# A change to a kernel

A Trainium2 kernel in raw Bass. Each change is traced through the code before it is run; then its result is given, and at the end why.

## The inputs

From the reference program:

~~~python
kernel_name = 'mk_seq_preln_d2_jaxref_r4_7e42b8'
~~~

The reference program's inputs, by name, type and shape:

~~~text
L0_attn_x: float32 [8, 1024, 256]
L0_attn_w_qkv: float32 [256, 768]
L0_attn_w_out: float32 [256, 256]
L0_ffn_proj: float32 [256, 16]
L0_ffn_C1: float32 [16, 128]
L0_ffn_Win1: float32 [257, 128]
L0_ffn_Wout1: float32 [1024, 128]
L0_ffn_C2: float32 [16, 128]
L0_ffn_Win2: float32 [1025, 128]
L0_ffn_Wout2: float32 [256, 128]
L1_attn_Wq_down: float32 [256, 1024]
L1_attn_Wk_down: float32 [256, 1024]
L1_attn_Wv_down: float32 [256, 1024]
L1_attn_Wq_up_c: float32 [64, 8]
L1_attn_Wq_up_e: float32 [64, 8]
L1_attn_Wk_up_c: float32 [64, 8]
L1_attn_Wk_up_e: float32 [64, 8]
L1_attn_Wv_up: float32 [64, 16]
L1_attn_Wc: float32 [256, 256]
L1_ffn_Ws1: float32 [256, 128]
L1_ffn_Ws2: float32 [128, 256]
L1_ffn_W1: float32 [8, 256, 128]
L1_ffn_W2: float32 [8, 128, 256]
L1_ffn_Wr: float32 [256, 8]
~~~

## The kernel

This version passes the check below. Parts that the changes do not touch are left out, as marked.

~~~python
import concourse.bass as bass
from concourse import mybir
from concourse.alu_op_type import AluOpType as ALU
from contextlib import ExitStack
F32 = mybir.dt.float32
BF16 = mybir.dt.bfloat16
ACT = mybir.ActivationFunctionType
AX = mybir.AxisListType
P = 128
BANK = 512
LN_EPS = 1e-5
NEG = -1.0e30
LOWEST = -3.0e38
B, T, D = 8, 1024, 256
H = 16
DH = D // H
TT = T // P
KD = D // P
NC = T // BANK
TPC = TT // NC
L = 64
E0, R, O = 16, 128, 1024
OC = O // P
NE, FE = 8, 128
# ... lines 25 to 32 left out
ROWS = ROWS_S + NP
STACK_DMAS = 6
NBUF = 3
# ... lines 36 to 42 stand in the diff
SPREAD = 1.0
WEIGHT_LOADS = 15
FOLD_LOADS = 3 + 2 + 10
SETUP_COPIES = (11, 10)
PACK_S, PACK_T = True, True
BANKS = (0, 1, 2, 3, 4, 6, 7)
SETUP_BANKS = 5
# ... lines 50 to 55 stand in the diff
    return max(P * j, BANK * c), BANK * (c + 1)
def key_tiles(c):
    return range(TPC * (c + 1))
# ... lines 59 to 75 left out
def normalisation(n, b, c):
    return [([("rstd", n, b, c)], "+xn"), ([("norm", n, b, c, 0)], ""), ([("norm", n, b, c, 1)], ""),
            ([("xt", n, b, c, 0)], ""), ([("xt", n, b, c, 1)], "-xn")]
def projection(b, l, c):
    steps = normalisation(2 * l, b, c)
    for m in range(2):
        for w in range(2):
            steps += [([("qk_", b, l, c, m, w)], "" if m or w else "+scratch"), ([("qk", b, l, c, m, w)], "")]
    old = values_before(b, l, c)
    if old:
        steps.append(("after", ("pv", UNIT[old[0], old[1], NG - 1, old[2]], TT - 1)))
    for tp in range(TPC // 2):
        steps += [([("v_", b, l, c, tp)], ""), ([("v", b, l, c, tp)], "")]
    return steps + [("after", ("p2", b, l, c, 1, 0)), ("after", ("p2", b, l, c, 1, 1)), ([], "-scratch")]
def splits(b, l, c, w):
    steps = []
    for m in range(2):
        steps.append(("after", ("qk", b, l, c, m, w)))
        steps += [([(kind, b, l, c, m, w)], "") for kind in (("rot", "add", "p0") if l else ()) + ("rest", "p1", "p2")]
    return steps
def attended(b, l, c):
    steps = [([("yt", b, l, c, 0)], ""), ([("yt", b, l, c, 1)], "")]
    for tp in range(TPC // 2):
        steps += [([("ao_", b, l, c, tp)], ""), ([("ao", b, l, c, tp)], "")]
# ... lines 100 to 109 stand in the diff
    for tp in range(TPC // 2):
        steps.append(([("fo", b, c, tp)], "-scratch" if tp else ""))
# ... lines 112 to 118 stand in the diff
    before = [("after", ("out", n // NC, n % NC))] if n >= 0 else []
    return before + [([("load", b, c)], ""), ([("stat", b, c)], "")]
TIMES = {
    "most": (0.0, ("DVE", 0.19)), "mx": (0.0, ("POOL", 1.15)),
    "load": (0.0, ("SP", 6.0)), "stat": (0.0, ("DVE", 2.2)), "rstd": (0.0, ("POOL", 1.35)), "norm": (0.0, ("ACT", 0.8)),
    "xt": (0.44, ("ACT", 0.6)), "yt": (0.44, ("ACT", 0.6)), "qk_": (0.86,), "qk": (0.86, ("ACT", 0.9)),
# ... lines 125 to 141 stand in the diff
            for p, width in score_parts(i) for h in range(0, HG, packed(width))]
def packed(width):
    return {P: 4, 2 * P: 2}.get(width, 1) if PACK_S else 1
# ... lines 145 to 150 left out
def windows():
    out = [([], [], loaded(0, 0) + loaded(0, 1) + projection(0, 0, 0)), ([(0, 0, 0)], [], projection(0, 0, 1))]
    for b in range(B):
        more = b + 1 < B
        ahead = loaded(b + 1, 0) + projection(b + 1, 0, 0) if more else []
        second = (loaded(b + 1, 1) + projection(b + 1, 0, 1) if more else []) + [("after", ("fo", b, 1, 1))] + projection(b, 1, 1)
        first = [("after", ("fo", b, 0, 1))] + projection(b, 1, 0)
        if b:
            out.append(([(b, 0, 1)], attended(b, 0, 0) + attended(b - 1, 1, 0) + first_ffn(b, 0) + second_ffn(b - 1, 0), []))
            out.append(([(b - 1, 1, 1)], attended(b, 0, 1) + first_ffn(b, 1), first + ahead))
            out.append(([(b, 1, 0)] + ([(b + 1, 0, 0)] if more else []), attended(b - 1, 1, 1) + second_ffn(b - 1, 1), second))
        else:
            out.append(([(0, 0, 1)], attended(0, 0, 0) + first_ffn(0, 0), ahead + first))
            out.append(([(0, 1, 0), (1, 0, 0)], attended(0, 0, 1) + first_ffn(0, 1), second))
    out.append(([(B - 1, 1, 1)], attended(B - 1, 1, 0) + second_ffn(B - 1, 0), []))
    out.append(([], attended(B - 1, 1, 1) + second_ffn(B - 1, 1), []))
    return out
class Plan:
    def __init__(self):
        self.order, self.at = [], {}
        self.pe, self.busy = 0.0, {"ACT": 0.0, "DVE": 0.0, "POOL": 0.0, "SP": 0.0}
        self.chains, self.ready, self.locks = [[] for _ in range(5)], [0.0] * 5, {}
        self.free, self.used, self.place = [0.0 if b >= SETUP_BANKS else NEVER for b in BANKS], [0] * len(BANKS), {}
        self.ring, self.st, self.stepped, self.steps, self.pvs, self.held = [], [], 0, {}, [], []
        self.parts, self.rows, self.out, self.moving = {}, {}, {}, 0.0
        self.s_unit, self.s_items, self.waiting, self.outputs, self.s_first, self.loads = 0, score_items(0), [], [], {}, {}
        self.done, self.open, self.next_load = {}, [0, 0], 0
    def put(self, item, end):
        self.order.append(item)
        self.at[item] = end
# ... lines 181 to 202 left out
        for item in step[0]:
# ... lines 204 to 218 left out
    def give(self, n):
        items, lock = self.chains[n].pop(0)
        through = self.ready[n]
        start = self.ready[n]
        spent = 0.0
        for item in items:
# ... lines 225 to 246 left out
            if item[0] == "mx":
                self.waiting.append((item[1], time + MARGIN))
# ... lines 249 to 282 left out
    def score(self):
        item = self.s_items.pop(0)
        u, i, h, p = item[1:]
        width = dict(score_parts(i))[p]
# ... lines 287 to 327 left out
        self.steps[u, j] = end
# ... lines 329 to 342 left out
        if any(item not in self.at for item in values):
# ... lines 344 to 383 left out
def program_order():
# ... lines 385 to 402 left out
    while main or todo or any(plan.chains) or plan.held or plan.outputs:
# ... lines 404 to 444 left out
        if plan.waiting:
            choices.append((max(plan.waiting[0][1], plan.ring_time()), RANK['mt'], plan.max_rows, ()))
        if plan.outputs and plan.may_normalise(plan.outputs[0][0]):
            choices.append((max(plan.outputs[0][1], plan.ring_time()), RANK['nm'], plan.normalise, ()))
        for n in range(2, 5):
            if plan.head(n):
                choices.append((plan.chain_time(n), 9, "wait", ()))
        if plan.may_load(plan.next_load):
            choices.append((max(plan.parts[key] for key in needed(plan.next_load)), 9, "wait", ()))
        for n in range(2):
            time = plan.chain_time(n)
            if time is not None and not takes_time(plan.head(n)):
                choices.append((time, 9, "wait", ()))
# ... lines 458 to 510 left out
    for item in ORDER:
        if item[0] in kinds:
# ... lines 513 to 528 left out
for _kind, *_key in ORDER:
# ... lines 530 to 533 left out
    elif _kind == "fo" and _key[2] == TPC // 2 - 1:
        VAR[2, _key[0], _key[1]] = len(VAR)
ENT = ordinals("epow")
MT = ordinals("mt")
MOST = ordinals("most")
KEEP = ordinals("keep")
UP = ordinals("up")
# ... lines 541 to 549 left out
def turned_slot(key):
    return 1 if key[0] == "xt" and key[1] in (0, 2) else 0
def plan_transposed():
    before, kept, readers, last = {}, {}, {}, {}
    for item in ORDER:
        kind = item[0]
        if kind in ("xt", "yt") and item[4] == 0:
            key = item[:4]
            old = last.get(turned_slot(key))
            if old:
                before[key], kept[key] = readers[old], old
# ... lines 561 to 569 stand in the diff
    return before, kept
T_BEFORE, T_KEPT = plan_transposed()
def x_slot(b, c):
# ... lines 573 to 577 left out
def transformer_kernel(nc, x_d, w_qkv_d, w_out_d, proj_d, c1_d, win1_d, wout1_d, c2_d, win2_d, wout2_d,
                       wqd_d, wkd_d, wvd_d, wquc_d, wque_d, wkuc_d, wkue_d, wvu_d, wc_d,
                       ws1_d, ws2_d, w1_d, w2_d, wr_d, cos_d, sin_d, kidx_d, out_d):
    ctx = ExitStack()
    with ctx:
        def sb(name, shape, dt=F32):
            return ctx.enter_context(nc.sbuf_tensor(name, shape, dt))
# ... lines 585 to 587 left out
        turned = sb("turned", [P, 2, KD, BANK])
        scratch = sb("scratch", [P, 8, BANK])
# ... lines 590 to 606 left out
        shift = sb("shift", [P, 4 * NC, TPC])
        minus = sb("minus", [P, 4 * NC, TPC])
        neg_half = sb("neg_half", [P, TPC])
# ... lines 610 to 624 stand in the diff
        sin = sb("sin", [P, T])
        ident = sb("ident", [P, P])
        ident_b = sb("ident_b", [P, P], BF16)
        mask_b = sb("mask_b", [P, BANK], BF16)
        kidx = sb("kidx", [P, 2, E0])
# ... lines 630 to 638 stand in the diff
        flag = sb("flag", [1, 1])
        flag_i = sb("flag_i", [1, 1], mybir.dt.int32)
# ... lines 641 to 647 stand in the diff
        z2 = scratch[:, 7]
        flat = probs[:].rearrange("p a h t -> p (a h t)")
        down = flat[:, 0:3 * KD * H * L].rearrange("p (w k n) -> p w k n", w=3, k=KD)
        dT = flat[:, 3 * KD * H * L:].rearrange("p (i d) -> p i d", d=D)
        early = scratch[:, 4:8].rearrange("p a n -> p (a n)")
        wo1_s = early[:, 0:O].rearrange("p (o r) -> p o r", r=R)
        wo2_s = early[:, O:O + KD * R].rearrange("p (o r) -> p o r", r=R)
        up = early[:, O + KD * R:O + KD * R + 3 * 2 * DH].rearrange("p (w n) -> p w n", w=3)
# ... lines 656 to 659 left out
        kept_d = nc.dram_tensor("kept", [B, NC, P, KD, BANK], F32)
# ... lines 661 to 701 left out
        a_ready = sem("a_ready")
# ... lines 703 to 710 left out
        dve_chain = sem("dve_chain")
# ... lines 712 to 720 left out
        def written(eng, key):
            b, n = PLACE[key]
            eng.wait_ge(full[b], n + 1)
        def arrived(eng, key):
            written(eng, key)
            return t_bank[PLACE[key][0]]
        def read_out(key):
            return drained[PLACE[key][0]]
        def in_sbuf(eng, key):
            b, n = PLACE[key]
            eng.wait_ge(drained[b], n + 1)
# ... lines 732 to 742 left out
        def _(sp):
# ... lines 744 to 763 left out
            def load_stack(u):
# ... lines 765 to 768 left out
                if u >= NBUF:
                    written(sp, last_transposed(u - NBUF, key_tiles(UNITS[u - NBUF][3])[-1]))
                loaded, i, n = stk_loaded[u % NBUF], u % NBUF, BANK * (c + 1)
                heads = slice(HG * g, HG * (g + 1))
                q = q_d[b][l][heads, :, :, BANK * c:BANK * (c + 1)]
                for r in range(2):
                    rows = slice(ROWS_T * r, ROWS_T * (r + 1))
# ... lines 776 to 781 left out
            def load_max(u):
                in_sbuf(sp, ("mt", u))
                sp.dma_start(stk_q[ROWS_S:ROWS, u % NBUF], mT[:]).then_inc(m_loaded, 16)
            def keep(b, c):
                for kd in range(KD):
                    in_sbuf(sp, ("xt", 3, b, c, kd))
                sp.dma_start(kept_d[b, c], turned[:, turned_slot(("xt", 3))]).then_inc(kept, 16)
            def store_x(b, c):
                in_sbuf(sp, ("down", b, c, 1))
# ... lines 791 to 794 left out
            for w, d in enumerate((wqd_d, wkd_d, wvd_d)):
                sp.dma_start(down[:, w], d.rearrange("(k p) n -> p k n", p=P)).then_inc(fold_loaded, 16)
# ... lines 797 to 800 left out
            for odd in range(2):
                part = up[L * odd:L * (odd + 1), :, DH * odd:DH * (odd + 1)]
                sp.dma_start(part[:, 0, 0:hd], wquc_d).then_inc(fold_loaded, 16)
                sp.dma_start(part[:, 0, hd:DH], wque_d).then_inc(fold_loaded, 16)
                sp.dma_start(part[:, 1, 0:hd], wkuc_d).then_inc(fold_loaded, 16)
                sp.dma_start(part[:, 1, hd:DH], wkue_d).then_inc(fold_loaded, 16)
# ... lines 807 to 820 stand in the diff
            assert len(weights) == WEIGHT_LOADS
            late = [weights]
            def load_weights():
                for dst, src in late[0]:
                    sp.dma_start(dst, src).then_inc(w_loaded, 16)
            for kind, *key in ORDER:
# ... lines 827 to 837 left out
                elif kind == "keep":
                    keep(*key)
# ... lines 840 to 847 left out
            with sp.If(routed > 0):
# ... lines 849 to 851 left out
                for n in range(NC * B):
# ... lines 853 to 855 left out
                    sp.wait_ge(g_add, NE * (n + 1))
# ... lines 857 to 859 left out
        def _(pe):
            def claim(key):
                b, n = PLACE[key]
                if n:
                    pe.wait_ge(drained[b], n)
                return t_bank[b], full[b]
            def tile(key):
                b = PLACE[key][0]
                return t_bank[b], full[b]
            def xT(n, b, c, kd):
                return turned[:, turned_slot(("xt", n)), kd, :]
            def need_xT(n, b, c):
                for kd in range(KD):
                    in_sbuf(pe, ("xt", n, b, c, kd))
# ... lines 874 to 905 left out
            def score(u, i, h, p):
                c, slot = UNITS[u][3], u % NBUF
                width = dict(score_parts(i))[p]
# ... lines 909 to 926 left out
            def scores_t(u, j, h):
# ... lines 928 to 932 left out
                cols, width = slice(a - BANK * c, z - BANK * c), z - a
                for k in range(packed_t(j, c)):
                    ins = pe.matmul(out[:, width * k:width * (k + 1)], stk_k[0:ROWS, slot, h + k, P * j:P * (j + 1)],
                                    stk_q[0:ROWS, slot, h + k, cols], start=True, stop=True)
                ins.then_inc(done, 1)
            def weigh_values(u, j):
# ... lines 939 to 941 left out
                else:
                    in_sbuf(pe, last_transposed(u, j))
                if j == 0 and u:
                    pe.wait_ge(o_drained, u)
                if g == 0 and j % TPC == 0:
                    for tp in range(TPC // 2):
                        in_sbuf(pe, ("v", b, l, j // TPC, tp))
                a, z = query_range(j, c)
                cols, v = slice(a - BANK * c, z - BANK * c), v_slot(b, l, j // TPC)
# ... lines 951 to 954 left out
            def normalise(u):
                out, done = claim(("nm", u))
                pe.wait_ge(o_drained, u + 1)
                for i in range(TPC):
                    ins = pe.transpose(out[:, P * i:P * (i + 1)], oT[:, u % 2, P * i:P * (i + 1)], ident[:])
                ins.then_inc(done, 1)
            def transposed_y(b, l, c, kd):
                in_sbuf(pe, ("nm", LAST_UNIT[b, l, c]))
                pt, done = claim(("yt", b, l, c, kd))
                for i in range(TPC):
                    ins = pe.transpose(pt[:, P * i:P * (i + 1)], y[:, PASS[b, l, c] % 2, i, P * kd:P * (kd + 1)], ident[:])
                ins.then_inc(done, 1)
            def project_y(i, b, l, c, tp):
                key = ("ao", b, l, c, tp)
                if i == 0:
                    for kd in range(KD):
                        in_sbuf(pe, ("yt", b, l, c, kd))
                    claim(key)
                pt, done = tile(key)
                yT = turned[:, turned_slot(("yt", b))]
# ... lines 975 to 1001 stand in the diff
                    claim(key)
                pt, done = tile(key)
                ins = pe.matmul(pt, w[:, kd, :], xT(n, b, c, kd), start=kd == 0, stop=kd == KD - 1)
                if kd == KD - 1:
                    ins.then_inc(done, 1)
            def hidden(b, c, o):
                if o == 0:
                    in_sbuf(pe, ("h1", b, c))
                pt, done = claim(("hid", b, c, o))
                pe.matmul(pt, wout1T[:, P * o:P * (o + 1)], z1, start=True, stop=True).then_inc(done, 1)
            def second_product(b, c, k):
                in_sbuf(pe, ("hid", b, c, k))
                acc, done = claim(("z", b, c)) if k == 0 else tile(("z", b, c))
                pe.matmul(acc, win2[:, k, :], hsb[k % 3], start=k == 0, stop=k == OC - 1)\
                    .then_inc(h_used if k < OC - 1 else done, 1)
            def last_product(b, c, tp):
                in_sbuf(pe, ("z", b, c))
                pt, done = claim(("fo", b, c, tp))
                for i in range(2):
                    ins = by_token(pt, lambda kd: z2, lambda kd: wout2T[:], i, 2 * tp + i, 1)
                ins.then_inc(done, 1)
            def expert_down(b, c, tp):
                in_sbuf(pe, ("up", b, c))
                pt, done = claim(("down", b, c, tp))
                for i in range(2):
                    ins = by_token(pt, lambda kd: hq[:], lambda kd: ws2[:], i, 2 * tp + i, 1)
                ins.then_inc(done, 1)
            def largest_gate():
                pe.wait_ge(gap_ready, NC * B + 1)
                pt, done = claim(("flag",))
                pe.transpose(pt[0:1, 0:P], gtop[:], ident[:]).then_inc(done, 1)
            def fold():
# ... lines 1034 to 1043 left out
                for w in range(3):
# ... lines 1045 to 1061 left out
                    for kd in range(KD):
                        for a in range(2):
                            ins = pe.transpose(pt[:, D * kd + P * a:D * kd + P * (a + 1)], wT[:, a, P * kd:P * (kd + 1)], ident[:])
                    ins.then_inc(w_full, 1)
                for a in range(2):
                    pt = setup_bank()
                    for i in range(4):
                        ins = pe.transpose(pt[:, P * i:P * (i + 1)], wo1_s[:, 4 * a + i, :], ident[:])
                    ins.then_inc(w_full, 1)
                pt = setup_bank()
                for i in range(KD):
                    ins = pe.transpose(pt[:, P * i:P * (i + 1)], wo2_s[:, i, :], ident[:])
# ... lines 1074 to 1078 left out
            for item in ORDER:
                kind, *key = item
                if kind == "xt":
                    transposed_x(*key)
                elif kind in ("qk_", "qk"):
                    project_qk(kind == "qk", *key)
                elif kind in ("v_", "v"):
# ... lines 1086 to 1097 left out
                    normalise(*key)
                elif kind == "yt":
                    transposed_y(*key)
# ... lines 1101 to 1108 stand in the diff
                    gates(*key)
                elif kind in ("h1_", "h1"):
                    wide_product(kind == "h1", ("h1", *key), 1, *key, win1)
                elif kind == "hid":
                    hidden(*key)
                elif kind == "z":
# ... lines 1115 to 1122 stand in the diff
                    expert_down(*key)
                elif kind == "flag":
                    largest_gate()
# ... lines 1126 to 1128 left out
            with pe.If(routed > 0):
                pe.wait_ge(main_done, 3)
                pe.wait_ge(g_loaded, 32)
                for q, (b, c, e) in enumerate(ROUTED):
# ... lines 1133 to 1136 left out
                    for kd in range(KD):
                        ins = pe.matmul(bank[2], g_w1[:, e, kd, :], turned[:, 0, kd, :], start=kd == 0, stop=kd == KD - 1)
# ... lines 1139 to 1142 left out
                    for t in range(TPC):
                        ins = by_token(bank[t // 2], lambda kd: hq[:], lambda kd: g_w2[:, e, :], t % 2, t, 1)
                    ins.then_inc(g_down, 1)
        @block.scalar
        def _(act):
            def copy_turned(item):
                key, kd = item[:4], item[4]
                if kd == 0 and key in T_BEFORE:
                    b, n = PLACE[T_BEFORE[key]]
                    act.wait_ge(full[b], n + 1)
                    if T_KEPT[key][:2] == ("xt", 3):
                        act.wait_ge(kept, 16 * (KEEP["keep", T_KEPT[key][2], T_KEPT[key][3]] + 1))
                pt = arrived(act, item)
                act.activation(turned[:, turned_slot(key), kd, :], pt, ACT.Copy).then_inc(read_out(item), 1)
            normed = []
            def normalised(n, b, c, a):
                i, src = NC * n + c, x[:, x_slot(b, c)]
                if a == 0:
                    act.wait_ge(ln_rstd, LN["rstd", n, b, c] + 1)
                    if normed:
                        bk, k = PLACE["xt", *normed[-1], KD - 1]
# ... lines 1164 to 1169 left out
            def copy_q(item):
# ... lines 1171 to 1177 left out
                pt = arrived(act, item)
                if l == 0:
                    if o >= PRING:
                        parts_in_dram(act, o - PRING)
                    act.activation(parts[:, o % PRING, 0], pt, ACT.Copy).then_inc(part0_ready, 1)
                act.activation(qf[o % QRING], pt, ACT.Copy).then_inc(read_out(item), 1)
            def part0(*key):
# ... lines 1185 to 1188 left out
                act.activation(parts[:, o % PRING, 0], qf[o % QRING], ACT.Copy).then_inc(part0_ready, 1)
            def part1(*key):
                o = PROJ["qk", *key]
                act.wait_ge(rest_ready, REST["rest", *key] + 1)
                act.activation(parts[:, o % PRING, 1], qf[o % QRING], ACT.Copy).then_inc(part1_ready, 1)
            def copy_v(item):
# ... lines 1195 to 1200 left out
                pt = arrived(act, item)
                act.activation(vaug[:, v_slot(b, l, c), 2 * tp:2 * tp + 2, :, 0:DH],
                               pt.rearrange("p (t h d) -> p t h d", t=2, h=H), ACT.Copy).then_inc(read_out(item), 1)
            def exponentials(u, j, h):
# ... lines 1205 to 1208 left out
                cols = slice(a - BANK * c, z - BANK * c)
                k = packed_t(j, c)
                src = arrived(act, ("st", u, j, h))[:, 0:k * (z - a)].rearrange("q (k w) -> q k w", k=k)
                act.activation(probs[:, step % PBUF, h:h + k, cols], src, ACT.Exp, scale=SCALE)\
                    .then_inc(read_out(("st", u, j, h)), 1)
            def copy_o(u):
                act.wait_ge(pv_done, PV["pv", u, key_tiles(UNITS[u][3])[-1]] + 1)
# ... lines 1216 to 1221 stand in the diff
                    act.wait_ge(h_used, (OC - 1) * ENT["epow", b, c] + o - 2)
                act.activation(hsb[o % 3], arrived(act, item), ACT.Gelu).then_inc(read_out(item), 1)
            def fold():
                units = [0]
                def copy(dst, n=BANK):
# ... lines 1227 to 1234 left out
                    act.activation(dst, src, ACT.Copy).then_inc(w_drained[0], 1)
# ... lines 1236 to 1245 left out
            for item in ORDER:
# ... lines 1247 to 1249 left out
                elif kind in ("xt", "yt"):
# ... lines 1251 to 1259 left out
                elif kind == "p1":
                    part1(*key)
                elif kind == "st":
# ... lines 1263 to 1273 stand in the diff
                elif kind == "hid":
                    gelu(item)
                elif kind == "fo":
                    last_fo[0] = item
                elif kind == "gate":
                    act.wait_ge(gap_ready, UP["up", *key] + 1)
                    act.activation(zsm[:, 1, :], zsm[:, 0, :], ACT.Exp).then_inc(egap_ready, 1)
                elif kind == "up":
# ... lines 1282 to 1284 left out
                    pt = arrived(act, item)
# ... lines 1286 to 1297 left out
        def _(pool):
# ... lines 1299 to 1304 left out
            done(pool.memset(ident[:], 0.0))
            done(pool.affine_select(out=ident[:], in_=ident[:], compare_op=ALU.not_equal, fill=1.0, base=0,
# ... lines 1307 to 1317 left out
            def inverse_root(n, b, c):
# ... lines 1319 to 1322 left out
                pool.tensor_tensor(shift[:, i], minus[:, i], rstd[:, i], ALU.mult).then_inc(ln_rstd, 1)
            def times_cos(*key):
# ... lines 1325 to 1332 left out
                pool.tensor_tensor(qc[w], qf[o % QRING], cos[:, cols], ALU.mult).then_inc(cos_ready, 1)
# ... lines 1334 to 1372 left out
            for kind, *key in ORDER:
# ... lines 1374 to 1387 left out
                elif kind == "epow":
                    pool.wait_ge(ent_var, ENT["epow", *key] + 1)
                    pool.tensor_tensor(zsm[:, 2, :], zsm[:, 1, :], neg_half[:], ALU.pow).then_inc(ent_rstd, 1)
                elif kind == "eroot":
                    pool.wait_ge(delta_ready, ENT["epow", *key] + 1)
                    pool.tensor_tensor(zsm[:, 5, :], zsm[:, 4, :], half[:], ALU.pow).then_inc(root_ready, 1)
        @block.vector
        def _(dve):
# ... lines 1396 to 1415 left out
            def swap_pairs(*key):
# ... lines 1417 to 1425 left out
                dve.tensor_tensor(qs[w], qs[w], sin[:, BANK * key[2]:BANK * (key[2] + 1)], ALU.mult).then_inc(sin_ready, 1)
            def maximum(u, i, h, p):
# ... lines 1428 to 1430 left out
                width = dict(score_parts(i))[p]
                k = packed(width)
                tile, most = arrived(dve, item)[:, 0:k * width], mx[:, u % 2, h:h + k, i - TPC * c, p]
                if BANK * p + width == P * (i + 1) and k == 1:
                    dve.tensor_tensor_reduce(tile, tile, mask_b[:, BANK - width:BANK], 1.0, LOWEST, ALU.add, ALU.max, most)\
                        .then_inc(read_out(item), 1)
                else:
                    dve.tensor_reduce(most, tile.rearrange("q (k w) -> q k w", k=k), AX.X, ALU.max)\
                        .then_inc(read_out(item), 1)
            def greater(u):
                in_sbuf(dve, score_items(u)[-1])
                dve.tensor_tensor(mx[:, u % 2, :, :, 1], mx[:, u % 2, :, :, 0], mx[:, u % 2, :, :, 1], ALU.max).then_inc(most_ready, 1)
            def max_rows(u):
                pt = arrived(dve, ("mt", u))
                if MT["mt", u]:
                    dve.wait_ge(m_loaded, 16 * MT["mt", u])
                dve.tensor_copy(mT[:], pt[0:NP * HG, 0:BANK // 2].bitcast(BF16)).then_inc(read_out(("mt", u)), 1)
            def normalise(u):
                b, l, g, c = UNITS[u]
                k = PASS[b, l, c]
                if g == 0 and k >= 2:
                    bk, t = PLACE["yt", *PASSES[k - 2], KD - 1]
                    dve.wait_ge(full[bk], t + 1)
                if u:
                    in_sbuf(dve, ("nm", u - 1))
                src = arrived(dve, ("nm", u)).rearrange("q (t h v) -> q t h v", t=TPC, h=HG)
# ... lines 1457 to 1459 left out
                dve.tensor_tensor(dst, src[:, :, :, 0:DH], w, ALU.mult).then_inc(read_out(("nm", u)), 1)
            def add_to_x(item, b, c, tp):
                pt = arrived(dve, item)
                tiles = x[:, x_slot(b, c), 2 * tp:2 * tp + 2, :]
                dve.tensor_tensor(tiles, pt.rearrange("p (t d) -> p t d", t=2), tiles, ALU.add).then_inc(read_out(item), 1)
            def residual(item, n, b, c, tp):
                add_to_x(item, b, c, tp)
                in_sbuf(dve, item)
                statistics(n, c, x[:, x_slot(b, c)], range(2 * tp, 2 * tp + 2))
            def wide(v):
                return v.rearrange("p (t a) -> p t a", a=1).broadcast_to([P, TPC, E0])
            def every(v):
                return v.rearrange("p (a k) -> p a k", a=1).broadcast_to([P, TPC, E0])
            zs, zq = cum[:, 0, 0:TPC, :], cum[:, 0, TPC:2 * TPC, :]
# ... lines 1474 to 1480 stand in the diff
                in_sbuf(dve, item)
                link(dve.tensor_tensor(zt[:], zc[:], zc[:], ALU.mult))
                link(dve.tensor_reduce(zsm[:, 1, :], zt[:], AX.X, ALU.add))
                dve.tensor_scalar(zsm[:, 1, :], zsm[:, 1, :], 1.0 / E0, LN_EPS, ALU.mult, ALU.add).then_inc(ent_var, 1)
            def entmax(b, c, part):
                n = ENT["epow", b, c]
                if part == 1:
                    dve.wait_ge(ent_rstd, n + 1)
                    link(dve.scalar_tensor_tensor(zc[:], zc[:], 0.5, wide(zsm[:, 2, :]), ALU.mult, ALU.mult))
                    link(dve.tensor_reduce(zsm[:, 0, :], zc[:], AX.X, ALU.max))
                    link(dve.tensor_tensor(zc[:], zc[:], wide(zsm[:, 0, :]), ALU.subtract))
                elif part == 2:
                    for t in range(TPC):
                        ins = dve.max(zs[:, t, 0:8], zc[:, t, :])
                    link(ins)
                    for t in range(TPC):
                        ins = dve.match_replace(zt[:, t, :], zs[:, t, 0:8], zc[:, t, :], LOWEST)
# ... lines 1498 to 1501 left out
                elif part == 3:
                    link(dve.tensor_tensor(zq, zs, zs, ALU.mult))
                    a = cum[:, 0]
                    for r, s in enumerate((1, 2)):
                        z = cum[:, 1 + r % 2]
                        dve.tensor_copy(z[:, :, 0:s], a[:, :, 0:s])
                        link(dve.tensor_tensor(z[:, :, s:E0], a[:, :, s:E0], a[:, :, 0:E0 - s], ALU.add))
                        a = z
                elif part == 4:
                    a = cum[:, 2]
                    for r, s in enumerate((4, 8)):
                        z = cum[:, 1 + r % 2]
                        dve.tensor_copy(z[:, :, 0:s], a[:, :, 0:s])
                        link(dve.tensor_tensor(z[:, :, s:E0], a[:, :, s:E0], a[:, :, 0:E0 - s], ALU.add))
                        a = z
                    inv = kidx[:, 1, :].rearrange("p (a k) -> p a k", a=1).broadcast_to([P, 2 * TPC, E0])
                    link(dve.tensor_tensor(cum[:, 1], a, inv, ALU.mult))
                    link(dve.tensor_tensor(zt[:], mean, mean, ALU.mult))
                    link(dve.tensor_tensor(zt[:], zt[:], square, ALU.subtract))
                    link(dve.tensor_tensor(zt[:], zt[:], one_k, ALU.add))
                elif part == 5:
                    link(dve.tensor_scalar(zt[:], zt[:], 1e-34, None, ALU.max))
                    link(dve.tensor_tensor(zw[:], mean, zs, ALU.subtract))
                    link(dve.scalar_tensor_tensor(zw[:], zw[:], 0.0, zw[:], ALU.max, ALU.mult))
# ... lines 1526 to 1528 left out
                    link(dve.tensor_tensor(zt[:], zw[:], zt[:], ALU.mult))
                    dve.tensor_reduce(zsm[:, 4, :], zt[:], AX.X, ALU.add).then_inc(delta_ready, 1)
                    link(dve.tensor_tensor(zw[:], zw[:], mean, ALU.mult))
                    link(dve.tensor_reduce(zsm[:, 3, :], zw[:], AX.X, ALU.add))
                    link(dve.tensor_tensor(zc[:], zc[:], wide(zsm[:, 3, :]), ALU.subtract))
# ... lines 1534 to 1547 stand in the diff
                    ins = dve.max(zt[:, t, 0:8], zc[:, t, 0:NE])
                link(ins)
                dve.tensor_tensor(zsm[:, 0, :], zt[:, :, 1], zt[:, :, 0], ALU.subtract).then_inc(gap_ready, 1)
            def gates(b, c):
                g = gate[:, b, TPC * c:TPC * (c + 1)]
                dve.wait_ge(egap_ready, UP["up", b, c] + 1)
# ... lines 1554 to 1556 left out
                link(dve.tensor_tensor(g, zc[:, :, 0:NE], zt[:, :, 0:1].broadcast_to([P, TPC, NE]), ALU.is_ge))
                link(dve.tensor_tensor(g, g, zsm[:, 2, :].rearrange("p (t a) -> p t a", a=1).broadcast_to([P, TPC, NE]), ALU.mult))
                n = UP["up", b, c]
# ... lines 1560 to 1562 left out
            def square_relu(item):
                n = UP[item]
                pt = arrived(dve, item)
                dve.wait_ge(relu_ready, n + 1)
                if n:
                    bk, k = PLACE["down", *sorted_up[n - 1], 1]
                    dve.wait_ge(full[bk], k + 1)
                dve.scalar_tensor_tensor(hq[:], pt, 0.0, hr[:], ALU.max, ALU.mult).then_inc(hq_ready, 1)
                dve.wait_ge(hq_ready, n + 1)
                dve.sem_inc(read_out(item), 1)
            sorted_up = [item[1:] for item in UP]
            def any_routed(item):
                pt = arrived(dve, item)
# ... lines 1576 to 1578 left out
                dve.sem_inc(read_out(item), 1)
            def fold():
# ... lines 1581 to 1593 left out
                        copy(dT[:, 2 * a:2 * a + 2, :])
                    copy(wT)
                    copy(wqkv[1][:, :, D * w:D * (w + 1)])
# ... lines 1597 to 1602 stand in the diff
                dve.memset(stk_k[ROWS_A:P, i, :, :], -1.0)
            dve.memset(o_bank, 0.0)
            dve.wait_ge(pool_chain, 8)
            dve.drain().then_inc(ready0, 1)
            for item in ORDER:
# ... lines 1608 to 1627 left out
                elif kind == "fo":
                    residual(item, 2, *key)
                elif kind == "logit":
                    centred_logits(item)
                elif kind == "ent":
                    entmax(*key)
                elif kind == "h1":
# ... lines 1635 to 1638 left out
                elif kind == "route":
# ... lines 1640 to 1651 left out
            with dve.If(routed > 0):
                for q, (b, c, e) in enumerate(ROUTED):
                    dve.wait_ge(g_relu, q + 1)
                    dve.scalar_tensor_tensor(hq[:], bank[2], 0.0, hr[:], ALU.max, ALU.mult).then_inc(g_square, 1)
# ... lines 1656 to 1694 left out
~~~

## The check

Each version is built for the chip and then run in the instruction-level simulator with its race detector on. The run must end, and the outputs must be finite and agree with the reference within bounds. A version can fail by a data race, a semaphore race, a deadlock, NaN or inf, wrong values, a read of memory that it has not written, or a refusal by the build. The simulator fills memory that was never written with NaN and refuses most reads of bytes that still belong to an earlier tile.

## Change 1, to the kernel above

~~~diff
--- before.py
+++ after.py
@@ -36,7 +36,11 @@
 PBUF = 4
 PRING = 4
 QRING, SRING = 4, 2
+S_BANKS = (0, 1, 2)
+ST_BANKS = (3, 4)
 O_BANK = 5
+X_BANKS = (6, 7)
+LAG = 2
 LEAD = 9.0
 PACE = 0.9
 DENSE = 2.0
@@ -50,6 +54,7 @@
 S_MOST, ST_MOST = 4, 3
 MARGIN = 2.0
 HOLD = 0
+STRIP = 32
 def score_parts(i):
     return [(p, min(BANK, P * (i + 1) - BANK * p)) for p in range(NC) if P * (i + 1) > BANK * p]
 def query_range(j, c):
@@ -100,10 +105,10 @@
     return [("after", ("nm", UNIT[b, l, NG - 1, c]))] + steps
 def first_ffn(b, c):
     steps = normalisation(1, b, c)
-    steps += [([("logit_", b, c)], ""), ([("logit", b, c)], ""), ([("epow", b, c)], "")]
+    steps += [([("lg", b, c)], ""), ([("logit", b, c)], ""), ([("epow", b, c)], "")]
     steps += [([("ent", b, c, k)], "") for k in range(1, 6)]
     steps += [([("eroot", b, c)], ""), ([("ent", b, c, 6)], ""), ([("at", b, c)], "+scratch"),
-              ([("g", b, c, 0)], ""), ([("g", b, c, 1)], ""), ([("h1_", b, c)], ""), ([("h1", b, c)], "")]
+              ([("g", b, c, 0), ("g", b, c, 1)], ""), ([("h1_", b, c)], ""), ([("h1", b, c)], "")]
     for o in range(OC + 1):
         steps += [([("hid", b, c, o)], "+gelu" if o == 0 else "")] if o < OC else []
         steps += [([("z", b, c, o - 1)], "-gelu" if o == OC else "")] if o else []
@@ -112,7 +117,7 @@
     return steps
 def second_ffn(b, c):
     return normalisation(3, b, c) + [
-        ([("keep", b, c)], ""), ([("route_", b, c)], ""), ([("route", b, c)], ""), ([("up_", b, c)], ""), ([("up", b, c)], ""),
+        ([("keep", b, c)], ""), ([("rt", b, c)], ""), ([("route", b, c)], ""), ([("up_", b, c)], ""), ([("up", b, c)], ""),
         ([("gate", b, c)], ""), ([("down", b, c, 0)], ""), ([("down", b, c, 1), ("out", b, c)], "")]
 def loaded(b, c):
     n = NC * b + c - X_SLOTS
@@ -125,17 +130,17 @@
     "rot": (0.0, ("DVE", 1.5), ("POOL", 1.0)), "add": (0.0, ("POOL", 1.2)), "p0": (0.0, ("ACT", 0.63)),
     "rest": (0.0, ("POOL", 1.16)), "p1": (0.0, ("ACT", 0.63)), "p2": (0.0, ("POOL", 1.16)),
     "v_": (0.86,), "v": (0.86, ("ACT", 0.6)), "ao_": (0.86,), "ao": (0.86, ("DVE", 1.9)),
-    "logit_": (0.89,), "logit": (0.89, ("DVE", 1.7)), "epow": (0.0, ("POOL", 1.0)), "ent": (0.0, ("DVE", 1.6)),
-    "eroot": (0.0, ("POOL", 1.0)), "at": (0.44, ("ACT", 0.6)), "g": (1.05, ("ACT", 0.6)), "h1_": (0.86,),
+    "lg": (0.55, ("ACT", 0.3)), "logit": (0.11, ("DVE", 1.7)), "epow": (0.0, ("POOL", 1.0)), "ent": (0.0, ("DVE", 1.6)),
+    "eroot": (0.0, ("POOL", 1.0)), "at": (0.44, ("ACT", 0.6)), "g": (0.55, ("ACT", 0.6)), "h1_": (0.86,),
     "h1": (0.86, ("DVE", 0.75)), "hid": (0.86, ("ACT", 0.6)), "z": (0.86,), "fo": (0.86, ("DVE", 1.9)),
-    "keep": (0.0,), "route_": (0.89,), "route": (0.89, ("DVE", 1.1)), "up_": (0.86,), "up": (0.86, ("ACT", 0.6), ("DVE", 0.75)),
+    "keep": (0.0,), "rt": (0.55, ("ACT", 0.3)), "route": (0.11, ("DVE", 1.1)), "up_": (0.86,), "up": (0.86, ("ACT", 0.6), ("DVE", 0.75)),
     "gate": (0.0, ("ACT", 0.3), ("DVE", 1.6)), "down": (0.86, ("DVE", 0.7)), "out": (0.0,),
 }
 OVERLAP = {"ACT": 0.1, "DVE": 0.08, "POOL": 0.0, "SP": 0.0}
 SEEN = 0.06
 HOP = 0.2
 NEVER = 1e9
-TILES = ("xt", "yt", "qk_", "v_", "ao_", "logit_", "at", "g", "h1_", "fo", "route_", "up_", "down")
+TILES = ("xt", "yt", "qk_", "v_", "ao_", "lg", "logit", "at", "g", "h1_", "fo", "rt", "route", "up_", "down")
 def score_items(u):
     b, l, g, c = UNITS[u]
     return [("s", u, i, h, p) for i in reversed(range(TPC * c, TPC * (c + 1)))
@@ -561,9 +566,9 @@
             last[turned_slot(key)] = key
         if kind in ("qk", "v"):
             readers["xt", 2 * item[2], item[1], item[3]] = item
-        elif kind in ("logit", "h1"):
+        elif kind in ("lg", "h1"):
             readers["xt", 1, item[1], item[2]] = item
-        elif kind in ("route", "up"):
+        elif kind in ("rt", "up"):
             readers["xt", 3, item[1], item[2]] = item
         elif kind == "ao":
             readers["yt", item[1], item[2], item[3]] = item
@@ -610,15 +615,15 @@
         half = sb("half", [P, TPC])
         wqkv = [sb(f"wqkv{l}", [P, KD, 3 * D]) for l in range(2)]
         wo = [sb(f"wo{l}", [P, KD, D]) for l in range(2)]
-        projw = sb("projw", [P, KD, E0])
-        c12 = sb("c12", [E0, 2, R])
+        projw = sb("projw", [P, KD, STRIP])
+        c12 = sb("c12", [STRIP + E0, R])
         win1 = sb("win1", [P, KD, R])
         bias1 = sb("bias1", [P, 1])
         wout1T = sb("wout1T", [R, O])
         win2 = sb("win2", [P, OC, R])
         bias2 = sb("bias2", [P, 1])
         wout2T = sb("wout2T", [R, D])
-        wr = sb("wr", [P, KD, NE])
+        wr = sb("wr", [P, KD, STRIP])
         ws1 = sb("ws1", [P, KD, FE])
         ws2 = sb("ws2", [P, D])
         cos = sb("cos", [P, T])
@@ -630,9 +635,10 @@
         zsm = sb("zsm", [P, 6, TPC])
         zc = sb("zc", [P, TPC, E0])
         zt = sb("zt", [P, TPC, E0])
-        zu = sb("zu", [P, TPC, E0])
+        narrow = sb("narrow", [P, P])
         zw = sb("zw", [P, TPC, E0])
         cum = sb("cum", [P, 3, 2 * TPC, E0])
+        zu = cum[:].rearrange("p a t e -> p (a t e)")[:, 0:TPC * (STRIP + E0)].rearrange("p (t e) -> p t e", t=TPC)
         gate = sb("gate", [P, B, TT, NE])
         gmax = sb("gmax", [P, NC * B])
         gtop = sb("gtop", [P, 1])
@@ -641,7 +647,7 @@
         qf = [scratch[:, i] for i in range(QRING)]
         qs = [scratch[:, QRING + i] for i in range(SRING)]
         qc = [scratch[:, QRING + SRING + i] for i in range(SRING)]
-        aT = scratch[0:E0, 0]
+        aT = scratch[0:STRIP + E0, 0]
         gsb = [scratch[:, 1], scratch[:, 2]]
         z1 = scratch[:, 3]
         hsb = [scratch[:, 4 + i] for i in range(3)]
@@ -807,14 +813,14 @@
                 sp.dma_start(part[:, 2], wvu_d).then_inc(fold_loaded, 16)
             weights = [
                 (wo[0][:], w_out_d.rearrange("(k p) n -> p k n", p=P)),
-                (projw[:], proj_d.rearrange("(k p) n -> p k n", p=P)),
-                (c12[:, 0], c1_d), (c12[:, 1], c2_d),
+                (projw[:, :, 0:E0], proj_d.rearrange("(k p) n -> p k n", p=P)),
+                (c12[0:E0], c1_d), (c12[STRIP:STRIP + E0], c2_d),
                 (win1[:], win1_d[0:D, :].rearrange("(k p) r -> p k r", p=P)),
                 (bias1[:], win1_d[D:D + 1, :].rearrange("a r -> r a")),
                 (win2[:], win2_d[0:O, :].rearrange("(o p) r -> p o r", p=P)),
                 (bias2[:], win2_d[O:O + 1, :].rearrange("a r -> r a")),
                 (wo[1][:], wc_d.rearrange("(k p) n -> p k n", p=P)),
-                (wr[:], wr_d.rearrange("(k p) n -> p k n", p=P)),
+                (wr[:, :, 0:NE], wr_d.rearrange("(k p) n -> p k n", p=P)),
                 (ws1[:], ws1_d.rearrange("(k p) f -> p k f", p=P)),
                 (ws2[:], ws2_d), (cos[:], cos_d), (sin[:], sin_d), (kidx[:], kidx_d),
             ]
@@ -975,27 +981,29 @@
                 ins = by_token(pt, lambda kd: yT[:, kd, :], lambda kd: wo[l][:, kd, :], i, 2 * tp + i, KD)
                 if i:
                     ins.then_inc(done, 1)
-            def small_product(a, key, n, b, c, w, width):
-                if a == 0:
-                    need_xT(n, b, c)
-                    claim(key)
-                pt, done = tile(key)
-                for i in range(2 * a, 2 * a + 2):
-                    for kd in range(KD):
-                        ins = pe.matmul(pt[:, width * i:width * (i + 1)], xT(n, b, c, kd)[:, P * i:P * (i + 1)], w[:, kd, :],
+            def narrow_product(key, n, b, c, w):
+                need_xT(n, b, c)
+                pt, done = claim(key)
+                for kd in range(KD):
+                    for t in range(TPC):
+                        ins = pe.matmul(pt[STRIP * t:STRIP * (t + 1), 0:P], w[:, kd, :], xT(n, b, c, kd)[:, P * t:P * (t + 1)],
                                         start=kd == 0, stop=kd == KD - 1)
-                if a:
-                    ins.then_inc(done, 1)
+                ins.then_inc(done, 1)
+            def by_tokens_again(key, source):
+                in_sbuf(pe, source)
+                pt, done = claim(key)
+                pe.transpose(pt[:, 0:P], narrow[:], ident[:]).then_inc(done, 1)
             def transposed_a(b, c):
                 pe.wait_ge(a_ready, ENT["epow", b, c] + 1)
                 pt, done = claim(("at", b, c))
                 for i in range(TPC):
-                    ins = pe.transpose(pt[0:E0, P * i:P * (i + 1)], zu[:, i, :], ident[:])
+                    ins = pe.transpose(pt[0:STRIP + E0, P * i:P * (i + 1)], zu[:, i, :], ident[:])
                 ins.then_inc(done, 1)
             def gates(b, c, n):
                 in_sbuf(pe, ("at", b, c))
                 pt, done = claim(("g", b, c, n))
-                pe.matmul(pt, c12[:, n, :], aT, start=True, stop=True).then_inc(done, 1)
+                strip = slice(STRIP * n, STRIP * n + E0)
+                pe.matmul(pt, c12[strip], aT[strip], start=True, stop=True).then_inc(done, 1)
             def wide_product(kd, key, n, b, c, w):
                 if kd == 0:
                     need_xT(n, b, c)
@@ -1101,8 +1109,10 @@
                 elif kind in ("ao_", "ao"):
                     pe.wait_ge(w_loaded, 16 * WEIGHT_LOADS)
                     project_y(kind == "ao", *key)
-                elif kind in ("logit_", "logit"):
-                    small_product(kind == "logit", ("logit", *key), 1, *key, projw, E0)
+                elif kind == "lg":
+                    narrow_product(item, 1, *key, projw)
+                elif kind == "logit":
+                    by_tokens_again(item, ("lg", *key))
                 elif kind == "at":
                     transposed_a(*key)
                 elif kind == "g":
@@ -1115,8 +1125,10 @@
                     second_product(*key)
                 elif kind == "fo":
                     last_product(*key)
-                elif kind in ("route_", "route"):
-                    small_product(kind == "route", ("route", *key), 3, *key, wr, NE)
+                elif kind == "rt":
+                    narrow_product(item, 3, *key, wr)
+                elif kind == "route":
+                    by_tokens_again(item, ("rt", *key))
                 elif kind in ("up_", "up"):
                     wide_product(kind == "up", ("up", *key), 3, *key, ws1)
                 elif kind == "down":
@@ -1216,6 +1228,12 @@
                 if u >= 2:
                     written(act, ("nm", u - 2))
                 act.activation(oT[:, u % 2], o_bank, ACT.Copy).then_inc(o_drained, 1)
+            last_narrow = []
+            def copy_narrow(item):
+                if last_narrow:
+                    written(act, last_narrow[-1])
+                last_narrow.append(("logit" if item[0] == "lg" else "route", *item[1:]))
+                act.activation(narrow[:], arrived(act, item)[:, 0:P], ACT.Copy).then_inc(read_out(item), 1)
             def gelu(item):
                 b, c, o = item[1:]
                 if o >= 3:
@@ -1263,11 +1281,13 @@
                     exponentials(*key)
                 elif kind == "o":
                     copy_o(*key)
+                elif kind in ("lg", "rt"):
+                    copy_narrow(item)
                 elif kind == "at":
                     done = len([1 for it in ORDER[:ORDER.index(item)] if it[0] == "p2"])
                     act.wait_ge(parts_ready, done)
                     pt = arrived(act, item)
-                    act.activation(aT, pt[0:E0, :], ACT.Copy).then_inc(read_out(item), 1)
+                    act.activation(aT, pt[0:STRIP + E0, :], ACT.Copy).then_inc(read_out(item), 1)
                 elif kind == "g":
                     pt = arrived(act, item)
                     act.activation(gsb[key[2]], pt, ACT.Copy).then_inc(read_out(item), 1)
@@ -1474,7 +1494,7 @@
             mean, square = cum[:, 1, 0:TPC, :], cum[:, 1, TPC:2 * TPC, :]
             one_k, count = every(kidx[:, 1, :]), every(kidx[:, 0, :])
             def centred_logits(item):
-                pt = arrived(dve, item)[:, 0:TPC * E0].rearrange("p (t e) -> p t e", t=TPC)
+                pt = arrived(dve, item)[:, 0:P].rearrange("p (t e) -> p t e", t=TPC)[:, :, 0:E0]
                 link(dve.tensor_reduce(zsm[:, 0, :], pt, AX.X, ALU.add))
                 link(dve.tensor_scalar(zsm[:, 0, :], zsm[:, 0, :], 1.0 / E0, None, ALU.mult))
                 dve.tensor_tensor(zc[:], pt, wide(zsm[:, 0, :]), ALU.subtract).then_inc(read_out(item), 1)
@@ -1534,14 +1554,15 @@
                 else:
                     dve.wait_ge(root_ready, n + 1)
                     link(dve.tensor_tensor(zc[:], zc[:], wide(zsm[:, 5, :]), ALU.add))
-                    dve.scalar_tensor_tensor(zu[:], zc[:], 0.0, zc[:], ALU.max, ALU.mult).then_inc(a_ready, 1)
+                    dve.scalar_tensor_tensor(zu[:, :, 0:E0], zc[:], 0.0, zc[:], ALU.max, ALU.mult)
+                dve.scalar_tensor_tensor(zu[:, :, STRIP:], zc[:], 0.0, zc[:], ALU.max, ALU.mult).then_inc(a_ready, 1)
             def gated(item, bias, gate_item, dst):
                 pt = arrived(dve, item)
                 in_sbuf(dve, gate_item)
                 dve.scalar_tensor_tensor(dst, pt, bias[:, 0:1], gsb[gate_item[3]], ALU.add, ALU.mult).then_inc(read_out(item), 1)
             def router(item):
                 b, c = item[1:]
-                pt = arrived(dve, item)[:, 0:TPC * NE].rearrange("p (t e) -> p t e", t=TPC)
+                pt = arrived(dve, item)[:, 0:P].rearrange("p (t e) -> p t e", t=TPC)[:, :, 0:NE]
                 dve.tensor_copy(zc[:, :, 0:NE], pt).then_inc(read_out(item), 1)
                 in_sbuf(dve, item)
                 for t in range(TPC):
@@ -1597,6 +1618,8 @@
                 for a in range(2):
                     copy(wout1T[:, BANK * a:BANK * (a + 1)])
                 copy(wout2T[:], D)
+            for w in (projw, wr):
+                dve.memset(w[:], 0.0)
             dve.memset(up, 0.0).then_inc(up_zeroed, 1)
             dve.memset(vaug[:], 1.0)
             for i in range(NBUF):
~~~

### Trace

1. Hunks in order.
 - Constants: `S_BANKS`, `ST_BANKS`, `X_BANKS`, `LAG` and `STRIP = 32`.
 - Step lists, `TIMES`, `TILES`, `plan_transposed`: `logit_`/`route_` become `lg`/`rt` with tiles of their own, and `g` 0 and 1 share one step.
 - Buffers: `projw` and `wr` widen to 32 columns, `c12` becomes [48, 128], `narrow` is added, and `zu` becomes a view of `cum`. `aT` grows to 48 partitions.
 - DMA: weights land in sub-slices of `projw`, `c12` and `wr`.
 - PE: `narrow_product`, `by_tokens_again`, `transposed_a` with 48 rows, `gates` on partition strips.
 - ACT: `copy_narrow`, and a 48-row copy to `aT`.
 - DVE: logits and router read strips, the end of `entmax` is rewritten, and `projw` and `wr` are zeroed.

2. Narrow product. For t = 0..3 the output is `pt[32t:32t+32, 0:128]`, lhsT is `w[:, kd, :]` (128 by 32) and rhs is 128 by 128. Does interleaving four accumulation groups in one bank lose partial sums? The order is kd=0 for t=0..3, then kd=1 for t=0..3. The Trainium skill's page "PSUM — Partial Sum Buffer" says a `first_mm` clears the bank only over the 32-partition quadrants it writes, and that groups in different quadrants are independent. The four outputs are exactly quadrants 0, 1, 2 and 3. The sums survive, and the start partitions 0/32/64/96 are legal column tiles.

3. Who fills columns 16..31 of `projw` and 8..31 of `wr`? `for w in (projw, wr): dve.memset(w[:], 0.0)` does, before `memset(up, 0.0).then_inc(up_zeroed, 1)`. The weight DMA must land afterwards. The lines that wait on `up_zeroed` and that call `load_weights` are left out, so the ordering of that pair is not settled here.

4. `narrow`. ACT writes it from the `lg` or `rt` tile and increments that tile's drained count. PE's `in_sbuf(pe, source)` waits for that, and the transpose of [128, 128] fp32 fills `pt[:, 0:P]`. The next `copy_narrow` first waits `written(act, last_narrow[-1])`, which is the full semaphore of the transpose that read it. The write-after-read is covered. After the transpose, column 32t + e holds expert e of token tile t, and `rearrange("p (t e)", t=4)[:, :, 0:E0]` picks the right columns.

5. `gates`. For n=1 the operands are `c12[32:48]` and `aT[32:48]`, both starting at partition 32, with a full-width output in its own claimed bank. For n=0 both start at 0. The two row tiles write separate claimed tiles, and both `c12` strips come from DMA. This is legal.

6. The `zu` view. `cum` is [P, 3, 8, 16], or 384 floats per partition. `zu` takes the first 4 × 48 = 192, so `zu[:, t, e]` is at float 48t + e. In the same numbering `zs` is 0..63, `zq` is 64..127 and `mean` is 128..191. The second strip `zu[:, t, 32:48]` covers 32..47, 80..95, 128..143 and 176..191: these are `zs[:, 2]`, `zq[:, 1]`, `mean[:, 0]` and `mean[:, 3]`. Sharing is safe only if `zu` is written after the last use of those values. Floats 16..31 of each `zu` row are never set as `zu`, but they hold old `cum` values, and `gates` never reads their rows of `aT`.

7. When is the strip written? The end of `entmax` reads:
 `else:` at sixteen spaces, then, inside it, `dve.wait_ge(root_ready, n + 1)`, the link of `zc`, and `zu[:, :, 0:E0]`. The next line, `dve.scalar_tensor_tensor(zu[:, :, STRIP:], zc[:], 0.0, zc[:], ALU.max, ALU.mult).then_inc(a_ready, 1)`, stands at sixteen spaces, level with `if part == 1:`. Is it still part of the `else`? Python says no: it follows the whole if/elif chain and runs on every call. `steps += [([("ent", b, c, k)], "") for k in range(1, 6)]` and `("ent", b, c, 6)` make six calls per (b, c). The printed branches of parts 1 and 3 contain no return.

8. First (b, c) by hand.
 - Part 1 ends with a linked `zc`. The stray op then writes floats 32..47 and the other three strips, and `a_ready` becomes 1.
 - Part 2 writes `zs` by `dve.max(zs[:, t, 0:8], ...)`. After that, the stray op replaces `zs[:, 2]` with max(zc,0)·zc, and `a_ready` becomes 2.
 - Part 3 starts with `link(dve.tensor_tensor(zq, zs, zs, ALU.mult))`. It reads `zs[:, 2]`, just written by an op that carries only `a_ready`, not `link`. The printed code makes DVE wait on no `a_ready`.
 The page "VectorE: DVE Perf Modes" says the DRAIN does not make a same-engine read-after-write safe and names a semaphore among the things that remove the stale read, which is what `link` provides elsewhere. This read-after-write is therefore unordered.
 - At the end of part 3 the stray op rewrites `zs[:, 2]`, `zq[:, 1]` and half of `mean`'s place. After part 4 it destroys the computed `mean[:, 0]` and `mean[:, 3]`, and part 5 uses `mean` in `dve.tensor_tensor(zw[:], mean, zs, ALU.subtract)`.

9. PE side. `transposed_a` does `pe.wait_ge(a_ready, ENT["epow", b, c] + 1)`. For the first pass that is 1, met after part 1. Six increments per pass take the count to 6, so the second pass's wait of 2 has been met since part 2 of the first pass. Does anything else hold PE until part 6? The printed `transposed_a` claims a bank and reads `zu`; its claim waits for the drain of that bank's earlier tile, not for `ent` 6. `a_ready` therefore no longer orders DVE's writes to `cum` in parts 2 to 6 before PE's transposes of `zu`. In practice PE could also pick up floats not yet computed.

10. Could this be a semaphore race or a hang? All `a_ready` increments come from DVE, in queue order, and nothing clears it; the surplus only releases a wait too soon. No wait is starved. Had the schedule been kind, the destroyed `zs` and `mean` would still give wrong entmax weights, finite in form.

11. Space. `c12` halves, `zu` vanishes as an allocation, and `narrow` adds 512 bytes per partition with small growth in `projw` and `wr`. The growth is small and the total cannot be formed.

12. Weighing. The narrow products, strips and transposes hold up. The dedented strip write runs six times per pass, into memory that aliases `zs`, `zq` and `mean`, and releases PE early. On every schedule the pair in step 8 lacks an ordering, and it arises during the first entmax, before any output can be compared. Wrong values follow from the same line but come later. The forecast is that the race detector reports a data race on `cum`/`zu`.

Verdict before the run: it fails with a data race (chance of passing: 3 in 100).

### Result

The version failed with a data race.

~~~text
RaceCondition: Single-core race (core 0)
READ(cum) without proper synchronization with prior op WRITE(cum) which is DVE instruction #274, but this READ is only synchronized with DVE instructions through #273.
Prior Instruction I-42394 : DVE TensorScalarPtr wait:S[dve_chain]>=23 out=[dt.float32@cum_set+32:[[384, 128], [48, 4], [1, 16]]] in=[dt.float32@zc_set:[[64, 128], [1, 64]], 0, dt.float32@zc_set:[[64, 128], [1, 64]]] op0=AluOpType.max reverse0=False op1=AluOpType.mult reverse1=False apply_transpose=False is_tensor_scalar_addr=False is_scalar_tensor_tensor=True is_tensor_tensor_scan=False negate_second_output=False  update:S[a_ready]++1
Current Instruction I-42403 : DVE TensorTensor out=[dt.float32@cum_set+64:[[384, 128], [1, 64]]] in=[dt.float32@cum_set:[[384, 128], [1, 64]], dt.float32@cum_set:[[384, 128], [1, 64]]] op=AluOpType.mult  update:S[dve_chain]++1
~~~

## Trying a fix

Steps 7 and 8 found this. The prior instruction, #274, is the dedented strip write: its `cum+32` with steps 48 and 1 is `zu[:, :, STRIP:]`, and it updates only `a_ready`. The current one is part 3's `zq` product. The write belongs inside the `else`.

~~~diff
--- before.py
+++ after.py
@@ -1556,5 +1556,5 @@
                     link(dve.tensor_tensor(zc[:], zc[:], wide(zsm[:, 5, :]), ALU.add))
                     dve.scalar_tensor_tensor(zu[:, :, 0:E0], zc[:], 0.0, zc[:], ALU.max, ALU.mult)
-                dve.scalar_tensor_tensor(zu[:, :, STRIP:], zc[:], 0.0, zc[:], ALU.max, ALU.mult).then_inc(a_ready, 1)
+                    dve.scalar_tensor_tensor(zu[:, :, STRIP:], zc[:], 0.0, zc[:], ALU.max, ALU.mult).then_inc(a_ready, 1)
             def gated(item, bias, gate_item, dst):
                 pt = arrived(dve, item)
~~~

Both strips are now written only in part 6, after the last printed uses of `zs` and `mean`, and `a_ready` rises once per pass, matching `ENT + 1`. The next pass overwrites `cum` only after `h1` has waited for gate 0, which follows the transposes, if the chains keep that order. The left-out ordering of the `projw` and `wr` memsets before their loads, and code the race hid, remain the risk; passing is likely. Chance of passing: 88 in 100.

The patched version passed the check.

The pass confirms that the strip write belongs in part 6, though no chip ran the patched version. The patch cures the fault, adds no wait and gives up nothing of the change. The forecast's order of gate 0, `h1` and the next pass is likely but not shown, since the call that passes `gate_item` and much of the planner are left out. The pass fits the order of the `projw` and `wr` memsets but does not test it alone. The check passed with no other line changed.

## Why change 1 failed

Two rules decide the case. Python's indentation, read from the code, fixes how often a line runs; and on a same-engine read-after-write the Trainium skill's VectorE page says the DRAIN does not make it safe. Before the change `zu` was a buffer of its own, and one write inside the `else` carried the one `a_ready` increment of each pass. On a chip parts of `zs` and `mean` would, by the code, be overwritten before part 5 uses them; the effect on output values was not run.

The trace in hindsight. Steps 7 and 8 decided the case, and they hold. Step 8 relied on what `link` does, whose body is left out; the `dve_chain` wait and update in the message support it.

Step 9's early release of PE through `a_ready` is a second effect of the same line, which the message does not name. The patched version lacks it, since six increments per pass become one.

Step 3 left open whether the zeroing of `projw` and `wr` precedes the weight DMA, because the waits are left out. The patched version keeps those lines and the simulator raised nothing there.

To carry over. When a change turns a buffer into a view of another and splits its write into two lines, check the indentation of each line against the branch chain, count its runs and increments per pass, and list which live values of the shared buffer its byte ranges cover.
